# A change to a kernel

A Trainium2 kernel in Tile. Each change is traced through the code before it is run; then its result is given, and at the end why.

## The inputs

From the reference program:

~~~python
kernel_name = 'mk_xattn_ffn_d2_seqx_r8_1f17cd'
~~~

The reference program's inputs, by name, type and shape:

~~~text
x: float32 [8, 128, 512]
ctx_4096: float32 [8, 128, 512]
mask_1x1xSxS2_ff0: float32 [1, 1, 128, 128]
L0_xattn_Wq: float32 [512, 512]
L0_xattn_bq: float32 [512]
L0_xattn_Wk: float32 [512, 512]
L0_xattn_bk: float32 [512]
L0_ffn_W: float32 [512, 512]
L0_ffn_b: float32 [512]
L0_ffn_A: float32 [64, 512]
L0_ffn_B: float32 [512, 64]
L0_ffn_gate_w: float32 [4, 512]
L0_ffn_gate_b: float32 [4]
L1_xattn_q_proj_w: float32 [4096, 512]
L1_xattn_k_proj_w: float32 [1024, 512]
L1_xattn_v_proj_w: float32 [1024, 512]
L1_xattn_o_proj_w: float32 [512, 4096]
L1_xattn_q_norm_w: float32 [128]
L1_xattn_k_norm_w: float32 [128]
L1_ffn_gate_w: int32 [512, 1792]
L1_ffn_gate_z: int32 [4, 1792]
L1_ffn_gate_s: float32 [4, 1792]
L1_ffn_up_w: int32 [512, 1792]
L1_ffn_up_z: int32 [4, 1792]
L1_ffn_up_s: float32 [4, 1792]
L1_ffn_down_w: int32 [1792, 512]
L1_ffn_down_z: int32 [14, 512]
L1_ffn_down_s: float32 [14, 512]
~~~

## The kernel

This version passes the check below. Parts that the changes do not touch are left out, as marked.

~~~python
import math
from contextlib import ExitStack, nullcontext
import concourse.bass as bass
import concourse.tile as tile
from concourse import mybir
from concourse.masks import make_identity
from concourse._compat import with_exitstack
F32 = mybir.dt.float32
F32R = mybir.dt.float32r
I32 = mybir.dt.int32
AF = mybir.ActivationFunctionType
ALU = mybir.AluOpType
AX = mybir.AxisListType
PSUM = bass.MemoryType.PSUM
P = 128
D = 512
KT = D // P
NB = 8
HB = 4
TOK = HB * P
NG = 8
NREP = 4
HD = 128
SQ = 32
NQ = P // SQ
IC = 1792
NI = IC // P
LN_EPS = 1e-5
RMS_EPS = 1e-5
def f32(ap):
    return ap.bitcast(F32)
@with_exitstack
def tile_layers(ctx: ExitStack, tc: tile.TileContext, t, out: bass.AP):
    nc = tc.nc
    def pool(stack, name, bufs, space=None, side="left"):
        kw = {"side": side}
        if space is not None:
            kw["space"] = space
        return stack.enter_context(tc.tile_pool(name=name, bufs=bufs, reuse_waits="tile", **kw))
# ... lines 40 to 43 left out
    dram = ctx.enter_context(tc.tile_pool(name="dram", bufs=1, space=bass.MemoryType.DRAM))
    ident = const.tile([P, P], F32, name="ident")
    make_identity(nc, ident)
    nhalf = const.tile([P, 16], F32, name="nhalf")
    nc.vector.memset(nhalf, -0.5)
    def split_pool(h, lo, src):
        nc.gpsimd.tensor_scalar(h, src, 1.0, 1.0, ALU.mult, ALU.mult)
        nc.gpsimd.tensor_tensor(lo, src, f32(h), ALU.subtract)
    def split_fast(h, lo, src):
        nc.scalar.copy(h, src)
        nc.vector.tensor_tensor(lo, src, f32(h), ALU.subtract)
    def split_both(h, lo, src):
        nc.scalar.copy(h, src)
        nc.gpsimd.tensor_tensor(lo, src, f32(h), ALU.subtract)
    def load_split(dram_ap, h, lo, split, n=D):
        s = stage.tile([P, D], F32, name="wstage")
        nc.sync.dma_start(s[:, :n], dram_ap)
        split(h, lo, s[:, :n])
    def mm3(o, ah, al, bh, bl, start, stop):
        nc.tensor.matmul(o, ah, bl, start=start, stop=False)
        nc.tensor.matmul(o, ah, bh, start=False, stop=False)
        nc.tensor.matmul(o, al, bh, start=False, stop=stop)
    def layernorm_stats(x, keep=None):
        st = small.tile([P, 6], F32, name="bnst")
        nc.vector.bn_stats(st, x)
        mv, rstd = keep or (small.tile([P, 2], F32, name="mv"), small.tile([P, 1], F32, name="rstd"))
        nc.vector.bn_aggr(mv, st)
        nc.gpsimd.tensor_scalar(rstd, mv[:, 1:2], 1.0, LN_EPS, ALU.mult, ALU.add)
        nc.gpsimd.tensor_tensor(rstd, rstd, nhalf[:, 0:1], ALU.pow)
        return mv, rstd
    def layernorm_x(x, stats=None):
        mv, rstd = stats or layernorm_stats(x)
        xn = stage.tile([P, D], F32, name="xn", bufs=2)
        nc.vector.tensor_scalar(xn, x, mv[:, 0:1], rstd, ALU.subtract, ALU.mult)
        return xn
    def layernorm_t(xn, nh, nl, cols, ps_tr, extra=None):
        tp = ps_tr.tile([P, KT, P], F32, name="tr")
        for k in range(KT):
            nc.tensor.transpose(tp[:, k, :], xn[:, k * P : (k + 1) * P], ident)
        if nh is not None:
            layernorm_cut(tp, nh, nl, cols, extra)
        return tp
    def layernorm_cut(tp, nh, nl, cols, extra=None):
        nc.scalar.copy(nh[:, :, cols], tp)
        nc.vector.tensor_tensor(nl[:, :, cols], tp, f32(nh[:, :, cols]), ALU.subtract)
        if extra is not None:
            nc.scalar.copy(extra[:, :, cols], tp)
    def layernorm_T(hf, ps_tr, extra=None, keep=None):
        nh = big.tile([P, KT, TOK], F32R, name="xnT_h")
        nl = big.tile([P, KT, TOK], F32R, name="xnT_l")
        for b in range(HB):
            st = keep and layernorm_stats(xs[hf][:, b, :], keep(b))
            layernorm_t(layernorm_x(xs[hf][:, b, :], st), nh, nl, slice(b * P, (b + 1) * P), ps_tr, extra)
        return nh, nl
    xs = [const.tile([P, HB, D], F32, name=f"xs{hf}") for hf in range(2)]
    NE = 5
    skv = ctx.enter_context(ExitStack())
    cpool = pool(skv, "cpool", 1, side="right")
    kvp = pool(skv, "kvp", 2, side="right")
# ... lines 103 to 105 left out
    cTh = [cpool.tile([P, KT, TOK], F32R, name=f"cT_h{hf}") for hf in range(2)]
    cTl = [cpool.tile([P, KT, TOK], F32R, name=f"cT_l{hf}") for hf in range(2)]
# ... lines 108 to 113 left out
    def tile_w0(nm):
        wts[nm] = tuple(
            w0.tile([P, KT, D], F32R, name=("wkf0_" if nm == "WkT" else "wq0_") + p) for p in "hl"
        )
    tile_w0("WqT")
    tile_w0("WkT")
    mvk = w0.tile([P, NB, 2], F32, name="mvk")
    rsk = w0.tile([P, NB], F32, name="rsk")
    vcol = w0.tile([P, KT], F32, name="vcol")
    ucol = w0.tile([P, KT], F32, name="ucol")
    usum = w0.tile([P, 1], F32, name="usum")
    trow = w0.tile([P, NB], F32, name="trow")
    def load_w0(nm, split):
        h, lo = wts[nm]
        for k in range(KT):
            load_split(t[nm][k * P : (k + 1) * P, :], h[:, k, :], lo[:, k, :], split)
    b0 = w0.tile([P, D], F32, name="b0")
    gb = w0.tile([P, 4], F32, name="gb")
    ag = w0.tile([P, KT, 68], F32, name="ag")
    bTh, bTl = (w0.tile([P, D], F32R, name=f"bT_{p}") for p in "hl")
    scale0 = 1.0 / math.sqrt(D)
    def proj_T(w, src, bias, dst, then=None):
        for j in range(KT):
            ps = ps_mm.tile([P, TOK], F32, name="mm")
            cols = slice(j * P, (j + 1) * P)
            for k in range(KT):
                mm3(
                    ps, w[0][:, k, cols], w[1][:, k, cols], src[0][:, k, :], src[1][:, k, :],
                    k == 0, k == KT - 1,
                )
            nc.scalar.activation(dst[:, j, :], ps, AF.Identity, bias=bias[:, j : j + 1])
            if then is not None:
                then(j)
    def dot(junk, a, b, o):
        nc.vector.scalar_tensor_tensor(junk, a, 1.0, b, ALU.mult, ALU.mult, accum_out=o)
    def layer0(hf):
# ... lines 150 to 152 left out
        for b in range(hf * HB, (hf + 1) * HB):
            w = stage.tile([P, D], F32, name="wstage")
            dot(w, xt[:, b - hf * HB, :], u_bc, trow[:, b : b + 1])
        tm = small.tile([P, HB], F32, name="tm")
# ... lines 157 to 159 left out
        sp = ps_s.tile([P, HB, P], F32, name="s")
# ... lines 161 to 166 left out
        nm = small.tile([P, HB], F32, name="nm")
        nc.vector.tensor_reduce(nm, sp, AX.X, ALU.max, negate=True)
        nms = l0.tile([P, HB], F32, name="nms")
# ... lines 170 to 172 left out
        pr = l0.tile([P, HB, P], F32, name="p0")
        sm = small.tile([P, HB], F32, name="sm")
# ... lines 175 to 179 left out
        rs = small.tile([P, HB], F32, name="rs")
        nc.vector.reciprocal(rs, sm)
        yield
        tp = ps_tr.tile([P, HB, P], F32, name="tr")
        for b in range(HB):
            nc.tensor.transpose(tp[:, b, :], pr[:, b, :], ident)
        pTh = l0.tile([P, HB, P], F32R, name="p0T")
        pTl = l0.tile([P, HB, P], F32, name="p0").bitcast(F32R)
        nc.scalar.copy(pTh, tp)
        nc.vector.tensor_tensor(pTl, tp, f32(pTh), ALU.subtract)
        for b in range(HB):
            ch, cl = (l0.tile([P, D], F32R, name=f"cn_{p}", bufs=1) for p in "hl")
            load_split(t["ctx"][hf * HB + b], ch, cl, split_pool)
            ps = ps_mm.tile([P, D], F32, name="mm")
# ... lines 194 to 198 left out
        xf = l0.tile([P, KT, TOK], F32, name="qx", bufs=2)
# ... lines 200 to 203 left out
        agp = ps_s.tile([P, HB, P], F32, name="s")
# ... lines 205 to 210 left out
        gs = l0.tile([P, HB, 4], F32, name="gs")
# ... lines 212 to 214 left out
        gm = l0.tile([P, HB], F32, name="gm")
        nc.vector.tensor_reduce(gm, gs, AX.X, ALU.max)
        ge = l0.tile([P, HB, 4], F32, name="ge")
        nc.vector.tensor_tensor(ge, gs, gm.unsqueeze(2).to_broadcast([P, HB, 4]), ALU.subtract)
        nc.scalar.activation(ge, ge, AF.Exp)
        gsum = l0.tile([P, HB], F32, name="gsum")
# ... lines 221 to 223 left out
        top = l0.tile([P, HB], F32, name="top")
        nc.vector.tensor_reduce(top, ge, AX.X, ALU.max)
        rtop = l0.tile([P, HB], F32, name="rtop")
        nc.vector.reciprocal(rtop, top)
        fac = l0.tile([P, HB, 4], F32, name="fac")
        nc.vector.tensor_tensor(fac[:, :, 0], top, rtop, ALU.mult)
        hi = l0.tile([P, HB, 4], F32, name="ghi")
        lo_ = l0.tile([P, HB, 4], F32, name="glo")
# ... lines 232 to 241 left out
        hm = l0.tile([P, HB, P], F32, name="p0")
# ... lines 243 to 252 left out
        tp = ps_tr.tile([P, HB, P], F32, name="tr")
        for b in range(HB):
            nc.tensor.transpose(tp[:, b, :], hm[:, b, :], ident)
        hmT = l0.tile([P, HB, P], F32R, name="p0T")
        nc.scalar.copy(hmT, tp)
        wh, wl = wts["WT"]
        for b in range(HB):
            cols = slice(b * P, (b + 1) * P)
            ps = ps_mm.tile([P, D], F32, name="mm")
# ... lines 262 to 266 left out
    def rms_factor(ssq, n, kind):
        ms = small.tile([P, 4], F32, name="ms" + kind)
        nc.gpsimd.tensor_scalar(ms[:, :n], ssq, 1.0 / HD, RMS_EPS, ALU.mult, ALU.add)
        r = small.tile([P, 4], F32, name="rr" + kind)
        nc.gpsimd.tensor_tensor(r[:, :n], ms[:, :n], nhalf[:, :n], ALU.pow)
        return r
    wqn = const.tile([P, HD], F32, name="wqn")
    wkn = const.tile([P, HD], F32, name="wkn")
    kT_d, v_d = {}, {}
    for g in range(NG):
        for hf in range(2):
            kT_d[g, hf] = dram.tile([P, NQ, HB * SQ], F32, name=f"kT_d{g}_{hf}")
            v_d[g, hf] = dram.tile([2, P, HB * HD], F32, name=f"v_d{g}_{hf}")
    kvw, kvo = {}, {}
    def kv_load(g):
        wst = kvw[g] = kvp.tile([P, KT, 2 * HD], F32, name="wkv", bufs=1)
        nc.sync.dma_start(wst, t["kvT"][g].rearrange("(k p) n -> p k n", p=P))
    def kv_cut(g):
        wst = kvw[g]
        wh, wl = kvw[g] = tuple(kvp.tile([P, KT, 2 * HD], F32R, name=f"wkv_{p}") for p in "hl")
        for k in range(KT):
            split_fast(wh[:, k, :], wl[:, k, :], wst[:, k, :])
    def kv_part(g, hf, b0_, ps=None):
        wh, wl = kvw[g]
        if b0_ == 0:
            kvo[g, hf] = (
                kvp.tile([P, HB, HD], F32, name="kn", bufs=1),
                kvp.tile([P, HB, HD], F32R, name="vh"),
                kvp.tile([P, HB, HD], F32R, name="vl"),
            )
        kn, vh, vl = kvo[g, hf]
        if ps is None:
            ps = ps_kv.tile([P, 2, 2 * HD], F32, name="kv")
            for i in range(2):
                cols = slice((b0_ + i) * P, (b0_ + i + 1) * P)
                for k in range(KT):
                    mm3(
                        ps[:, i, :], cTh[hf][:, k, cols], cTl[hf][:, k, cols], wh[:, k, :], wl[:, k, :],
                        k == 0, k == KT - 1,
                    )
            both = [(slice(b0_, b0_ + 2), ps)]
            ps = [ps[:, i, :] for i in range(2)]
        else:
            both = [(slice(b0_ + i, b0_ + i + 1), ps[i].unsqueeze(1)) for i in range(2)]
        ssq = small.tile([P, 2], F32, name="kssq")
        for i in range(2):
            junk = small.tile([P, HD], F32, name="junk", bufs=2)
            nc.scalar.activation(junk, ps[i][:, 0:HD], AF.Square, accum_out=ssq[:, i : i + 1])
        for bs, pp in both:
            nc.scalar.copy(vh[:, bs, :], pp[:, :, HD:])
            nc.vector.tensor_tensor(vl[:, bs, :], pp[:, :, HD:], f32(vh[:, bs, :]), ALU.subtract)
        rk = rms_factor(ssq, 2, "k")
        for i in range(2):
            nc.vector.scalar_tensor_tensor(
                kn[:, b0_ + i, :], ps[i][:, 0:HD], rk[:, i : i + 1], wkn, ALU.mult, ALU.mult
            )
    def kv_out(g, hf):
        kn, vh, vl = kvo.pop((g, hf))
        nc.sync.dma_start(v_d[g, hf][0], f32(vh).rearrange("p b d -> p (b d)"))
        nc.sync.dma_start(v_d[g, hf][1], f32(vl).rearrange("p b d -> p (b d)"))
        kb = kvp.tile([P, NQ, HB, SQ], F32, name="kT", bufs=1)
        nc.vector.transpose(
            kb.rearrange("p j b a -> p b j a"), kn.rearrange("p b (j c) -> p b j c", c=SQ)
        )
        nc.sync.dma_start(kT_d[g, hf], kb.rearrange("p j b a -> p j (b a)"))
    def kv_group(g):
        kv_load(g)
        kv_cut(g)
        for hf in range(2):
            for b0_ in (0, 2):
                kv_part(g, hf, b0_)
            kv_out(g, hf)
    c_st = [l0.tile([P, KT, TOK], F32, name="k0T", bufs=2) for _ in range(2)]
    wk_st, wq_st = (l0.tile([P, KT, D], F32, name="qx", bufs=2) for _ in range(2))
    bq_bc, bk_bc = (l0.tile([P, D], F32R, name=f"cn_{p}", bufs=1).bitcast(F32) for p in "hl")
    wkT_st = big.tile([P, KT, D], F32, name="xnT_h")
    wqT_st = big.tile([P, KT, D], F32, name="xnT_l")
    xnT0 = [tuple(big.tile([P, KT, TOK], F32R, name=f"xnT_{p}") for p in "hl") for _ in range(1)]
    u_d = dram.tile([1, D], F32, name="u_d")
    qTs0 = [None, None]
    def load_c(hf, k):
        nc.sync.dma_start(c_st[hf][:, k, :], t["ctxT"][k * P : (k + 1) * P, hf * TOK : (hf + 1) * TOK])
    def stats(b):
        layernorm_stats(xs[b // HB][:, b % HB, :], (mvk[:, b, :], rsk[:, b : b + 1]))
    xnb0 = {}
    def normed(b):
        xnb0[b] = layernorm_x(xs[b // HB][:, b % HB, :], (mvk[:, b, :], rsk[:, b : b + 1]))
    def turned(b):
        xnb0[b] = layernorm_t(xnb0[b], None, None, None, ps_tr)
    def cut0(b):
        layernorm_cut(xnb0[b], *xnT0[b // HB], slice(b % HB * P, (b % HB + 1) * P))
    def turns(b):
        turned(b)
        cut0(b)
    def times(w_st, b_bc, k):
        nc.gpsimd.tensor_tensor(w_st[:, k, :], w_st[:, k, :], b_bc, ALU.mult)
    def column(w_st, col, k):
        nc.scalar.activation(w_st[:, k, :], w_st[:, k, :], AF.Identity, accum_out=col[:, k : k + 1])
    with tc.manual_schedule():
        w0_st = kvw[0] = kvp.tile([P, KT, 2 * HD], F32, name="wkv", bufs=1)
# ... lines 367 to 369 left out
        nc.sync.dma_start(wqn, t["qnw"].to_broadcast([P, HD]))
        nc.sync.dma_start(wkn, t["knw"].to_broadcast([P, HD]))
        for k in range(KT):
            rows = slice(k * P, (k + 1) * P)
            nc.sync.dma_start(wq_st[:, k, :], t["Wq"][rows, :])
            nc.sync.dma_start(wk_st[:, k, :], t["Wk"][rows, :])
        for b in range(HB):
            nc.sync.dma_start(xs[0][:, b, :], t["x"][b])
        nc.sync.dma_start(bq_bc, t["bq"].to_broadcast([P, D]))
        wh, wl = kvw[0] = tuple(kvp.tile([P, KT, 2 * HD], F32R, name=f"wkv_{p}") for p in "hl")
        banks = [ps_kv.tile([P, 2, 2 * HD], F32, name="kv")[:, 0, :] for _ in range(3)]
        banks.append(ps_s.tile([P, HB, P], F32, name="s")[:, 0:2, :].rearrange("p a b -> p (a b)"))
        for k in range(KT):
            split_fast(wh[:, k, :], wl[:, k, :], w0_st[:, k, :])
            split_fast(cTh[0][:, k, :], cTl[0][:, k, :], c_st[0][:, k, :])
            for b, ps in enumerate(banks):
                cols = slice(b * P, (b + 1) * P)
                mm3(ps, cTh[0][:, k, cols], cTl[0][:, k, cols], wh[:, k, :], wl[:, k, :], k == 0, k == KT - 1)
        kv_load(1)
        for k in range(KT):
            nc.sync.dma_start(wkT_st[:, k, :], t["WkT"][k * P : (k + 1) * P, :])
        for b in range(HB):
            nc.sync.dma_start(xs[1][:, b, :], t["x"][HB + b])
        for k in range(KT):
            load_c(1, k)
        nc.sync.dma_start(bk_bc, t["bk"].to_broadcast([P, D]))
        for k in range(KT):
            nc.sync.dma_start(wqT_st[:, k, :], t["WqT"][k * P : (k + 1) * P, :])
        wq_, wk_ = wts["WqT"], wts["WkT"]
        for k in range(KT):
            split_fast(wq_[0][:, k, :], wq_[1][:, k, :], wq_st[:, k, :])
            (split_both if k > 1 else split_fast)(wk_[0][:, k, :], wk_[1][:, k, :], wk_st[:, k, :])
        mh, ml = wts["M"] = tuple(l0.tile([P, KT, D], F32, name="qx", bufs=2).bitcast(F32R) for _ in range(2))
        def product(j, ks):
            if ks[0] == 0:
                pm[j] = ps_mm.tile([P, D], F32, name="mm")
            cols = slice(j * P, (j + 1) * P)
            for k in ks:
                mm3(pm[j], wq_[0][:, k, cols], wq_[1][:, k, cols], wk_[0][:, k, :], wk_[1][:, k, :], k == 0, k == KT - 1)
        def product_cut(j):
            split_fast(mh[:, j, :], ml[:, j, :], pm[j])
        pm = {}
        product(0, range(KT))
        nc.vector.scalar_tensor_tensor(wkn, wkn, 1.0 / math.sqrt(HD), wqn, ALU.mult, ALU.mult)
        for b0_ in (0, 2):
            kv_part(0, 0, b0_, banks[b0_ : b0_ + 2])
        stats(0)
        stats(1)
        product_cut(0)
        product(1, range(KT))
        stats(2)
        stats(3)
        product_cut(1)
        product(2, range(KT))
        for b in range(2):
            normed(b)
        product(3, (0, 1))
        for b in range(2):
            turned(b)
        for k in range(KT):
            times(wkT_st, bq_bc, k)
        product(3, (2, 3))
        product_cut(2)
        cut0(0)
        normed(2)
        cut0(1)
        normed(3)
        turned(2)
        turned(3)
        kv_cut(1)
        cut0(2)
        product_cut(3)
        cut0(3)
        for k in range(KT):
            column(wkT_st, vcol, k)
        kv_out(0, 0)
        for b in range(HB):
            stats(HB + b)
        kv_part(1, 0, 0)
        qTs0[0], qTs0[1] = (w0.tile([P, KT, TOK], F32R, name="wkf0_" + p).bitcast(F32) for p in "hl")
        for k in range(KT):
            times(wqT_st, bk_bc, k)
            column(wqT_st, ucol, k)
        normed(HB)
        normed(HB + 1)
        def second_context(k):
            split_both(cTh[1][:, k, :], cTl[1][:, k, :], c_st[1][:, k, :])
        proj_T(wts["M"], xnT0[0], vcol, qTs0[0], second_context)
        nc.sync.dma_start(u_d.rearrange("o (k p) -> p (o k)", p=P), ucol)
        xnT0.append(tuple(big.tile([P, KT, TOK], F32R, name=f"xnT_{p}") for p in "hl"))
        turns(HB)
        normed(HB + 2)
        turns(HB + 1)
        normed(HB + 3)
        u_bc = l0.tile([P, HB, P], F32R, name="p0T").bitcast(F32).rearrange("p b c -> p (b c)")
        nc.sync.dma_start(u_bc, u_d.to_broadcast([P, D]))
        turns(HB + 2)
        turns(HB + 3)
    proj_T(wts["M"], xnT0[1], vcol, qTs0[1])
    nc.vector.tensor_reduce(usum, u_bc, AX.X, ALU.add)
    A, B = layer0(0), layer0(1)
    nc.sync.dma_start(b0, t["ffn_b"].to_broadcast([P, D]))
    nc.sync.dma_start(gb, t["gate_b"].to_broadcast([P, 4]))
    nc.sync.dma_start(ag, t["agT"].rearrange("p (k r) -> p k r", r=68))
    bs = stage.tile([P, D], F32, name="wstage")
# ... lines 475 to 486 left out
    kv_part(1, 0, 2)
    kv_out(1, 0)
    for b0_ in (0, 2):
        kv_part(0, 1, b0_)
    kv_out(0, 1)
    for b0_ in (0, 2):
        kv_part(1, 1, b0_)
    kv_out(1, 1)
    for g in range(2, 4):
        kv_group(g)
    s0.close()
    sg_sb = const.tile([P, NI, KT], F32, name="sg_sb")
    su_sb = const.tile([P, NI, KT], F32, name="su_sb")
    sd_sb = const.tile([P, KT, NI], F32, name="sd_sb")
# ... lines 501 to 507 left out
    mask_sb = wk.tile([P, NQ, P], F32, name="mask_sb", bufs=1)
    MS = ("gate", "up", "down")
    zc = wk.tile([P, len(MS), NI, D // SQ], F32, name="zc", bufs=1)
# ... lines 511 to 518 left out
    NU = NG * NB
# ... lines 520 to 523 left out
    def load_dma(kind, v, k):
        g = wsets[v][0]
        w = staged[kind, v, k] = pst.tile([P, D], F32, name="wst")
        if kind == "q":
            src = t["qpT"][k * P : (k + 1) * P, g * D : (g + 1) * D]
        else:
            src = t["opT"][(g * NREP + k) * HD : (g * NREP + k + 1) * HD, :]
        nc.sync.dma_start(w, src)
    def wo_tiles(v):
        return tuple(pwo.tile([P, D], F32R, name=f"wo{v % 2}_{p}") for p in "hl")
    def load_cut(kind, v, k):
        if (kind, v, k) in ready:
            h, lo = ready[kind, v, k]
        else:
            h, lo = wo_tiles(v) if kind == "o" else (pwq.tile([P, D], F32R, name=f"wq_{p}") for p in "hl")
        src = staged.pop((kind, v, k))
        nc.scalar.copy(h, src)
        (nc.gpsimd if v else nc.vector).tensor_tensor(lo, src, f32(h), ALU.subtract)
        (wq if kind == "q" else wo)[v, k] = (h, lo)
    def k_load(g, hf):
        kTt[g, hf] = pk.tile([P, NQ, HB, SQ], F32, name="kT")
        nc.sync.dma_start(
            kTt[g, hf].rearrange("p i b a -> p i (b a)"), kT_d[g, hf].rearrange("(i c) j e -> (c j) i e", c=SQ)
        )
    def v_load(g, hf):
        for i, (d, p) in enumerate(((vht, "h"), (vlt, "l"))):
            d[g, hf] = pv.tile([P, HB, HD], F32R, name=f"v{p}")
            nc.sync.dma_start(
                f32(d[g, hf]).rearrange("p b d -> p (b d)"), v_d[g, hf][i].rearrange("(j c) e -> c j e", j=NQ)
            )
    def q_mm(u, ks):
        j, i = divmod(u, HB)
        v, cols = wset[j], slice(i * P, (i + 1) * P)
        nh, nl = xn1[blocks[j][1]]
        if ks[0] == 0:
            qps[u] = ps_q.tile([P, D], F32, name="mm")
        for k in ks:
            mm3(qps[u], nh[:, k, cols], nl[:, k, cols], *wq[v, k], k == 0, k == KT - 1)
    def q_ssq(u):
        ssq = qss[u] = small.tile([P, NREP], F32, name="qssq")
        for r in range(NREP):
            junk = wk.tile([P, HD], F32, name="junkq", bufs=1)
            nc.scalar.activation(
                junk, qps[u][:, r * HD : (r + 1) * HD], AF.Square, accum_out=ssq[:, r : r + 1]
            )
    def q_rms(u):
        rqs[u] = rms_factor(qss.pop(u), NREP, "q")
    def q_turn(u):
        q = wk.tile([P, NREP, HD], F32, name="q", bufs=1)
        nc.vector.tensor_tensor(
            q, qps.pop(u).rearrange("p (r d) -> p r d", d=HD),
            rqs.pop(u).unsqueeze(2).to_broadcast([P, NREP, HD]), ALU.mult,
        )
        qb = qbs[u] = wk.tile([P, NQ, NREP, SQ], F32, name="qb", bufs=1)
        nc.vector.transpose(
            qb.rearrange("p j r a -> p r j a"), q.rearrange("p r (j c) -> p r j c", c=SQ)
        )
    def write(src, name):
        d = dram.tile([P, NQ, NREP * SQ], F32, name=name)
        nc.sync.dma_start(d, src.rearrange("p j i a -> p j (i a)"))
        return d
    def read(dst, d):
        nc.sync.dma_start(dst, d.rearrange("(i c) j e -> (c j) i e", c=SQ))
    def q_write(u):
        q_d[u] = write(qbs.pop(u), f"q_d{u}")
    def q_read(u):
        qTs[u] = wk.tile([P, NQ, NREP * SQ], F32, name="qT", bufs=6)
        read(qTs[u], q_d[u])
    def s_mm(u):
        j, i = divmod(u, HB)
        sp = sps[u] = ps_s.tile([P, NQ, P], F32, name="s")
        for r in range(NQ):
            nc.tensor.matmul(
                sp[:, r, :], qTs[u][:, r, :], kTt[blocks[j]][:, :, i, :], start=True, stop=True
            )
    def s_max(u):
        sp = sps[u]
        nc.vector.tensor_tensor(sp, sp, mask_sb, ALU.add)
        nms[u] = small.tile([P, NQ], F32, name="nm")
        nc.vector.tensor_reduce(nms[u], sp, AX.X, ALU.max, negate=True)
    def s_exp(u):
        pr = prs[u] = ppr.tile([P, NQ, P], F32, name="pr")
        sm = sms[u] = small.tile([P, NQ], F32, name="sm")
        for r in range(NQ):
            nc.scalar.activation(
                pr[:, r, :], sps[u][:, r, :], AF.Exp, bias=nms[u][:, r : r + 1], accum_out=sm[:, r : r + 1]
            )
    def s_norm(u):
        rs = small.tile([P, NQ], F32, name="rs")
        nc.vector.reciprocal(rs, sms[u])
        pr = prs[u]
        nc.gpsimd.tensor_tensor(pr, pr, rs.unsqueeze(2).to_broadcast([P, NQ, P]), ALU.mult)
    def p_turn(u):
        pb = pbs[u] = wk.tile([P, NQ, NQ, SQ], F32, name="pb", bufs=1)
        nc.vector.transpose(
            pb.rearrange("p j i a -> p i j a"), prs.pop(u).rearrange("p i (j c) -> p i j c", c=SQ)
        )
    def p_write(u):
        p_d[u] = write(pbs.pop(u), f"p_d{u}")
    def p_read(u):
        tps[u] = wk.tile([P, NREP, P], F32, name="pT")
        read(tps[u], p_d[u])
    def p_cut(u):
        ph, pl = pTs[u] = tuple(pat.tile([P, NREP, P], F32R, name=f"pT_{p}") for p in "hl")
        nc.scalar.copy(ph, tps[u])
        nc.gpsimd.tensor_tensor(pl, tps[u], f32(ph), ALU.subtract)
    def av_mm(u):
        j, i = divmod(u, HB)
        av = avs[u] = ps_o.tile([P, NQ, P], F32, name="o")
        vh, vl = vht[blocks[j]][:, i, :], vlt[blocks[j]][:, i, :]
        ph, pl = pTs[u]
        nc.tensor.matmul(av, vl, ph, start=True, stop=False)
        nc.tensor.matmul(av, vh, ph, start=False, stop=False)
        nc.tensor.matmul(av, vh, pl, start=False, stop=True)
    def av_hi(u):
        aTs[u] = tuple(pat.tile([P, NREP, P], F32R, name=f"aT_{p}") for p in "hl")
        nc.scalar.copy(aTs[u][0], avs[u])
    def av_cut(u):
        if u not in aTs:
            av_hi(u)
        ah, al = aTs[u]
        nc.vector.tensor_tensor(al, avs[u], f32(ah), ALU.subtract)
    def o_mm(u):
        j, i = divmod(u, HB)
        ah, al = aTs[u]
        po = pos[u] = ps_o.tile([P, D], F32, name="o")
        for r in range(NREP):
            wh, wl = wo[wset[j], r]
            nc.tensor.matmul(po, ah[:, r, :], wl, start=r == 0, stop=False)
            nc.tensor.matmul(po, ah[:, r, :], wh, start=False, stop=False)
        for r in range(NREP):
            nc.tensor.matmul(po, al[:, r, :], wo[wset[j], r][0], start=False, stop=r == NREP - 1)
    def o_add(u):
        j, i = divmod(u, HB)
        x = xs[blocks[j][1]][:, i, :]
        nc.vector.tensor_tensor(x, pos[u], x, ALU.add)
    wint = {
        (m, c): dram.tile([P, D], F32, name=f"wint_{m}{c}") for m in ("gate", "up", "down") for c in range(NI)
    }
    def int_dma(m, c):
        wi = staged[m, c] = wk.tile([P, NREP, P], F32, name="qT", bufs=6).bitcast(I32).rearrange("p r c -> p (r c)")
        nc.sync.dma_start(wi, t[m + "_w"][c * P : (c + 1) * P, :])
    def int_sub(m, c):
        z = wk.tile([P, NREP, HD], F32, name="q", bufs=1).rearrange("p r d -> p (r d)")
        nc.vector.transpose(
            z.rearrange("p (b a) -> p b a", a=SQ),
            zc[:, MS.index(m), c, :].unsqueeze(2).to_broadcast([P, D // SQ, SQ]),
        )
        wi = staged.pop((m, c))
        wf = wi.bitcast(F32)
        nc.scalar.copy(wf, wi)
        nc.gpsimd.tensor_tensor(wi.bitcast(F32R), wf, z, ALU.subtract)
        staged[m, c] = wf
    def int_store(m, c):
        nc.sync.dma_start(wint[m, c], staged.pop((m, c)))
    early, et = {}, {}
    def spare(p):
        return pwq.tile([P, D], F32R, name=f"wq_{p}")
    def early_w(m, c):
        et[m, c] = spare("h" if m == "gate" else "l")
        nc.sync.dma_start(f32(et[m, c]), wint[m, c])
    def early_unit(m, g, c):
        i = len(fill)
        p, n = {"q": (ps_q, "mm"), "s": (ps_s, "s"), "t": (ps_tr, "tr"), "o": (ps_o, "o")}[BANKS[-1 - i]]
        ps = p.tile([P, D], F32, name=n)
        nh, nl = xn2[0]
        w = et[m, c][:, g * P : (g + 1) * P]
        nc.tensor.matmul(ps, w, nl[:, g, :], start=True, stop=False)
        nc.tensor.matmul(ps, w, nh[:, g, :], start=False, stop=True)
        s = (sg_sb if m == "gate" else su_sb)[:, c, g : g + 1]
        if i == 3:
            et[m, c, g] = wk.tile([P, NQ, NREP, SQ], F32, name="qb", bufs=1).rearrange("p j r a -> p (j r a)")
            nc.scalar.activation(et[m, c, g], ps, AF.Copy, scale=s)
            return
        if g % 2 == 0:
            et[m, c, g] = wk.tile([P, NREP, P], F32, name="qT", bufs=6).rearrange("p r c -> p (r c)")
            nc.scalar.activation(et[m, c, g], ps, AF.Copy, scale=s)
            return
        d = et[m, c, g - 1]
        if m == "gate" and g == 1:
            a2 = wk.tile([P, NREP, HD], F32, name="q", bufs=1).rearrange("p r d -> p (r d)")
            nc.scalar.activation(a2, ps, AF.Copy, scale=s)
            nc.gpsimd.tensor_tensor(d, d, a2, ALU.add)
        else:
            nextV.append(lambda: nc.vector.scalar_tensor_tensor(d, ps, s, d, ALU.mult, ALU.add))
        if g == KT - 1:
            nextS.append((m, c))
    def early_sum(m, c):
        nc.gpsimd.tensor_tensor(et[m, c, 0], et[m, c, 0], et[m, c, 2], ALU.add)
    def early_tanh(c):
        early[c] = fth.tile([P, TOK], F32, name="the")
        nc.scalar.activation(early[c], et["gate", c, 0], AF.Tanh, scale=0.5)
    def early_gate(c):
        nc.vector.scalar_tensor_tensor(early[c], early[c], 1.0, et["gate", c, 0], ALU.add, ALU.mult)
    def early_up(c):
        nc.vector.scalar_tensor_tensor(early[c], early[c], 0.5, et["up", c, 0], ALU.mult, ALU.mult)
    def first_o(k):
        nc.scalar.copy(wo[0, k][0], staged["o", 0, k])
    def first_rest(k):
        h, lo = wo[0, k]
        (nc.vector if k in (1, 2) else nc.gpsimd).tensor_tensor(lo, staged.pop(("o", 0, k)), f32(h), ALU.subtract)
    tasks = {}
    def at(n, kind, fn, *a):
        tasks.setdefault((n, kind), []).append((fn, a))
    cuts = {("q", 1): (-6, -5, -4, 0), ("q", 8): (45, 48, 51, 52), ("o", 6): (44, 45, 46, 47), ("o", 7): (48, 49, 50, 51)}
# ... lines 729 to 732 left out
    for n, kind, v, k in sorted(order):
        at(n, "cut", load_cut, kind, v, k)
        at(max(n - (1 if (kind, v) == ("o", 1) else 2), -7), "load", load_dma, kind, v, k)
    for k in range(KT):
        at(k // 2 - 3, "load", load_dma, "o", 0, k)
        at(-1, "cut", first_o, k)
        at(-1, "cut2" if k in (1, 2) else "cut1", first_rest, k)
    for j, (g, hf) in enumerate(blocks[1:], 1):
        at(HB * j - 6, "load", k_load, g, hf)
        at(HB * j - 5, "load", v_load, g, hf)
    for i in range(3 * NI):
        m, c = MS[i % 3], i // 3
        at(i * 4 // 3, "int", int_dma, m, c)
        at(i * 4 // 3 + 1, "sub", int_sub, m, c)
        at(i * 4 // 3 + 2, "store", int_store, m, c)
    for c in range(NE):
        for m in ("gate", "up"):
            at(NU - 8 + c, "load", early_w, m, c)
    fill = [(m, g, c) for c in range(NE) for m in ("gate", "up") for g in range(KT)]
    nextV, nextS, nextG = [], [], []
    def early_act():
        for m, c in nextG:
            if m == "gate":
                early_tanh(c)
    def early_add():
        for fn in nextV:
            fn()
        nextV.clear()
    def early_vec():
        early_add()
        for m, c in nextG:
            (early_gate if m == "gate" else early_up)(c)
        nextG.clear()
    def early_pool():
        for m, c in nextS:
            early_sum(m, c)
        nextG.extend(nextS)
        nextS.clear()
    def fillers(count):
        for _ in range(count):
            early_unit(*fill.pop(0))
    def norm_stats(b):
        xst[b] = layernorm_stats(xs[b // HB][:, b % HB, :])
    def norm_x(b):
        xnb[b] = layernorm_x(xs[b // HB][:, b % HB, :], xst[b])
    def norm_turn(b):
        hf, i = divmod(b, HB)
        if i == 0:
            xn2[hf] = tuple(big.tile([P, KT, TOK], F32R, name=f"xnT_{p}") for p in "hl")
        xnb[b] = layernorm_t(xnb[b], None, None, None, ps_tr)
    def norm_cut(b):
        hf, i = divmod(b, HB)
        layernorm_cut(xnb[b], *xn2[hf], slice(i * P, (i + 1) * P))
    BANKS = "qtsq" "tqst" "qtsq" "tqst" "qtss" "qqst" "qssq" "sqso" "qsoq" "soqs"
# ... lines 787 to 790 left out
    HEAD = ["load", "int", (5, q_read), "store", (2, p_read), "kv0", (0, av_cut)]
    ROUND = HEAD + [
# ... lines 793 to 796 left out
    ENTRY = [
# ... lines 798 to 802 left out
    LN = HEAD + [
# ... lines 804 to 808 left out
    LATE = HEAD + [
# ... lines 810 to 815 left out
    LAST = HEAD + [
# ... lines 817 to 819 left out
    def round_(n):
        seq = ROUND
        if n in (-2, -1):
            seq = ENTRY
        if n >= NU - 3 * HB:
            seq = LN
        if n >= NU - 7:
            seq = LATE
            at(n, "fill0", fillers, 0 if n == NU - 7 else 3)
            at(n, "fill1", fillers, 4 if n == NU - 7 else 1)
        if n > NU - HB:
            seq = LAST
        for it in seq:
            if callable(it):
                it()
            elif isinstance(it, str):
                for fn, a in tasks.get((n, it), []):
                    fn(*a)
            elif it[1] in (norm_stats, norm_x, norm_turn, norm_cut):
                if n + it[0] in norms:
                    it[1](norms[n + it[0]])
            elif 0 <= n + it[0] < NU:
                it[1](n + it[0], *it[2:])
# ... lines 843 to 864 left out
    with tc.manual_schedule():
# ... lines 866 to 871 left out
        at(-7, "kv0", kv_cut, NG - 1)
        at(-2, "kv", kv_part, NG - 1, 1, 2)
        at(-2, "kvout", kv_out, NG - 1, 1)
        def entry_done():
            nonlocal fth, pwo, pat, ps_tr, ps_o
            skv.close()
            fth = pool(ctx, "fth", NE, side="right")
            pwo = pool(l1s, "pwo", 4, side="right")
            pat = pool(l1s, "pat", 2, side="right")
            ps_tr = pool(l1s, "ps_tr1", 2, PSUM)
            ps_o = pool(l1s, "ps_o", 2, PSUM)
            for k in range(KT):
                ready["o", 1, k] = wo_tiles(1)
            for k in range(KT):
                wo[0, k] = wo_tiles(0)
        fth = pwo = pat = ps_o = None
        at(-1, "kv0", entry_done)
        for n in range(-7, NU):
            round_(n)
# ... lines 891 to 914 left out
    acc = fa.tile([P, KT, 2, TOK], F32, name="acc")
    def weights(m, c):
        wf = fw.tile([P, D], F32R, name=f"wf_{m}")
        nc.sync.dma_start(f32(wf), wint[m, c])
        return wf
    def unit(eng, wf, g, rhs, s, dst, first, hs=(0, 1)):
        ps = ps_f.tile([P, 2, TOK], F32, name="f")
        w = wf[:, g * P : (g + 1) * P]
        for hf in hs:
            rh, rl = rhs(hf)
            nc.tensor.matmul(ps[:, hf, :], w, rl, start=True, stop=False)
            nc.tensor.matmul(ps[:, hf, :], w, rh, start=False, stop=True)
        sl = slice(hs[0], hs[-1] + 1)
        ps, dst = ps[:, sl, :], dst[:, sl, :]
        if first:
            nc.scalar.activation(dst, ps, AF.Copy, scale=s)
        elif eng == "P":
            nc.vector.scalar_tensor_tensor(ps, ps, s, dst, ALU.mult, ALU.add)
            return ps
        elif eng == "A":
            a2 = fa.tile([P, 2, TOK], F32, name="tmp", bufs=4)[:, sl, :]
            nc.scalar.activation(a2, ps, AF.Copy, scale=s)
            nc.gpsimd.tensor_tensor(dst, dst, a2, ALU.add)
        else:
            nc.vector.scalar_tensor_tensor(dst, ps, s, dst, ALU.mult, ALU.add)
    def late(c):
        return nc.vector if c == ORDER[-1] else nc.gpsimd
    hts, wfs, gu, ths, upf = {}, {}, {}, {}, {}
    def up_unit(m, g, c):
        s_sb = sg_sb if m == "gate" else su_sb
        if g == 0:
            wfs[m] = weights(m, c)
        one = c == ORDER[-1] or m == "up" and c not in ORDER[:3]
        a = 0 if one else g - g % 2
        if g == a:
            gu[m, g] = fp.tile([P, 2, TOK], F32, name=f"{m}{g}", bufs=2)
        upf[c] = unit(
            "P" if one and (m, g) == ("up", KT - 1) else "V", wfs[m], g, lambda hf: (xn2[hf][0][:, g, :], xn2[hf][1][:, g, :]),
            s_sb[:, c, g : g + 1], gu[m, a], g == a, (1,) if c < NE else (0, 1),
        )
    def part(ap, c):
        return ap[:, 1:, :] if c < NE else ap
    def merge(m, c):
        a, b = (part(gu[m, g], c) for g in (0, 2))
        late(c).tensor_tensor(a, a, b, ALU.add)
    def silu(c):
        ga = part(gu["gate", 0], c)
        ths[c] = fh.tile([P, 2, TOK], F32, name="th", bufs=3)
        th = part(ths[c], c)
        nc.scalar.activation(th, ga, AF.Silu)
    def gated(c):
        th = hts[c] = ths.pop(c)
        up = upf.pop(c)
        nc.vector.tensor_tensor(part(th, c), part(th, c), part(gu["up", 0], c) if up is None else up, ALU.mult)
    def cast(c):
        th = hts[c]
        hh, hl = (fh.tile([P, 2, TOK], F32R, name=f"h_{p}") for p in "hl")
        if c < NE and c != ORDER[-1]:
            nc.scalar.copy(hh[:, 0, :], early[c])
        nc.scalar.copy(part(hh, c), part(th, c))
        hts[c] = (th, hh, hl)
    def rest(c):
        th, hh, hl = hts[c]
        if c < NE and c != ORDER[-1]:
            late(c).tensor_tensor(hl[:, 0, :], early[c], f32(hh[:, 0, :]), ALU.subtract)
        late(c).tensor_tensor(part(hl, c), part(th, c), part(f32(hh), c), ALU.subtract)
    def on_act(c):
        i = ORDER.index(c)
        return (1, 3) if c >= NE else (3,)
    def down_unit(o, c, hs=None, eng=None):
        if o == 0 and hs != (1,):
            wfs["down", c] = weights("down", c)
        hh, hl = first_h if hs == (0,) else hts[c][1:]
        if eng is None:
            eng = "A" if o in on_act(c) else "V"
        unit(
            eng, wfs["down", c], o, lambda hf: (hh[:, hf, :], hl[:, hf, :]),
            sd_sb[:, o, c : c + 1], acc[:, o], c == ORDER[0], hs or (0, 1),
        )
    first_h = []
    def first_half():
        c = ORDER[-1]
        first_h.extend(fh.tile([P, 1, TOK], F32R, name=f"h1_{p}", bufs=1) for p in "hl")
        nc.scalar.copy(first_h[0][:, 0, :], early[c])
        nc.gpsimd.tensor_tensor(first_h[1][:, 0, :], early[c], f32(first_h[0][:, 0, :]), ALU.subtract)
    ORDER = [c for i in range(NE - 1) for c in (NE + i, i + 1)] + list(range(2 * NE - 1, NI)) + [0]
    DOWN = iter([(o, c) for c in ORDER[:-1] for o in (0, 1, 3, 2)])
    def emit(seq, i):
        c = ORDER[i] if i < NI else NI
        for it in seq.split():
            k, j = it[0], it[1:]
# ... lines 1006 to 1026 left out
    ET = mybir.EngineType
    with tc.manual_schedule(engines={ET.PE, ET.DVE, ET.Activation, ET.Pool}):
        c = ORDER[-1]
        def downs(engs):
            for e in engs:
                down_unit(*next(DOWN), eng=e)
        gated(ORDER[-2])
        up_unit("gate", 0, c)
        up_unit("gate", 1, c)
        cast(ORDER[-2])
        rest(ORDER[-2])
        downs("A")
        up_unit("gate", 2, c)
        up_unit("gate", 3, c)
        downs("V")
        up_unit("up", 0, c)
        silu(c)
        up_unit("up", 1, c)
        downs("VA")
        up_unit("up", 2, c)
        up_unit("up", 3, c)
        gated(c)
        cast(c)
        downs("V")
        rest(c)
        downs("AVV")
        def turn(hf, b, engs):
            xt = xs[hf]
            tp = ps_f.tile([P, 2, TOK], F32, name="f")
            for i in range(2):
                cols = slice((b + i) * P, (b + i + 1) * P)
                for o in range(KT):
                    nc.tensor.transpose(tp[:, i, o * P : (o + 1) * P], acc[:, o, hf, cols], ident)
            for i, e in enumerate(engs):
                x = xt[:, b + i, :]
                if e == "A":
                    a2 = fa.tile([P, 2, TOK], F32, name="tmp", bufs=4)[:, 0, :]
                    nc.scalar.copy(a2, tp[:, i, :])
                    nc.gpsimd.tensor_tensor(x, a2, x, ALU.add)
                else:
                    nc.vector.tensor_tensor(x, tp[:, i, :], x, ALU.add)
                nc.sync.dma_start(out[hf * HB + b + i], x)
        for o, e in zip(range(KT), "VAVV"):
            down_unit(o, c, (1,), e)
        turn(0, 0, "AV")
        turn(0, 2, "AV")
        turn(1, 0, "AV")
        turn(1, 2, "VV")
def kernel(**inputs):
    import numpy as np
    import concourse.bacc as bacc
    from concourse.bass_utils import run_bass_kernel_spmd
    g = {k: np.asarray(v) for k, v in inputs.items()}
    kp = g["L1_xattn_k_proj_w"].T.reshape(D, NG, HD)
    vp = g["L1_xattn_v_proj_w"].T.reshape(D, NG, HD)
    lay = {
        "x": g["x"],
        "ctx": g["ctx_4096"],
        "ctxT": g["ctx_4096"].reshape(NB * P, D).T,
        "mask": g["mask_1x1xSxS2_ff0"].reshape(P, P),
        "WqT": g["L0_xattn_Wq"].T,
        "WkT": g["L0_xattn_Wk"].T,
        "Wq": g["L0_xattn_Wq"],
        "Wk": g["L0_xattn_Wk"],
        "bq": g["L0_xattn_bq"].reshape(1, D),
        "bk": g["L0_xattn_bk"].reshape(1, D),
        "WT": g["L0_ffn_W"].T,
        "ffn_b": g["L0_ffn_b"].reshape(1, D),
        "agT": np.concatenate([g["L0_ffn_A"], g["L0_ffn_gate_w"]]).reshape(68, KT, P).transpose(2, 1, 0).reshape(P, KT * 68),
        "BT": g["L0_ffn_B"].T,
        "gate_b": g["L0_ffn_gate_b"].reshape(1, 4),
        "qpT": g["L1_xattn_q_proj_w"].T,
        "kvT": np.concatenate([kp, vp], axis=2).transpose(1, 0, 2),
        "opT": g["L1_xattn_o_proj_w"].T,
        "qnw": g["L1_xattn_q_norm_w"].reshape(1, HD),
        "knw": g["L1_xattn_k_norm_w"].reshape(1, HD),
        "gate_w": g["L1_ffn_gate_w"].reshape(KT, P, NI, P).transpose(2, 1, 0, 3).reshape(NI * P, D),
        "gsT": g["L1_ffn_gate_s"].reshape(KT, NI, P).transpose(2, 1, 0).reshape(P, NI * KT),
        "up_w": g["L1_ffn_up_w"].reshape(KT, P, NI, P).transpose(2, 1, 0, 3).reshape(NI * P, D),
        "usT": g["L1_ffn_up_s"].reshape(KT, NI, P).transpose(2, 1, 0).reshape(P, NI * KT),
        "down_w": g["L1_ffn_down_w"],
        "dsT": g["L1_ffn_down_s"].reshape(NI, KT, P).transpose(2, 1, 0).reshape(P, KT * NI),
    }
    zs = [g[f"L1_ffn_{m}_z"].reshape(KT, NI, P).transpose(1, 0, 2).reshape(NI, D) for m in ("gate", "up")]
    zs.append(g["L1_ffn_down_z"])
    lay["zc"] = np.stack(zs).reshape(3, NI, D // SQ, SQ).transpose(3, 0, 1, 2).reshape(SQ, 3 * NI * D // SQ)
    lay = {k: np.ascontiguousarray(v) for k, v in lay.items()}
    nc = bacc.Bacc("TRN2", target_bir_lowering=False, num_devices=1)
    aps, arrays = {}, {}
    for k, a in lay.items():
        arrays[f"in_{k}"] = a
        aps[k] = nc.dram_tensor(f"in_{k}", a.shape, mybir.dt.from_np(a.dtype), kind="ExternalInput").ap()
    o = nc.dram_tensor("out_0", (NB, P, D), F32, kind="ExternalOutput").ap()
    with tile.TileContext(nc, schedule_with_timeline_sim=True) as tc:
        tile_layers(tc, aps, o)
    r = run_bass_kernel_spmd(nc, [arrays], core_ids=[0])
    return r.results[0]["out_0"]
~~~

## The check

Each version is built for the chip and then run in the instruction-level simulator with its race detector on. The run must end, and the outputs must be finite and agree with the reference within bounds. A version can fail by a data race, a semaphore race, a deadlock, NaN or inf, wrong values, a read of memory that it has not written, or a refusal by the build. The simulator fills memory that was never written with NaN and refuses most reads of bytes that still belong to an earlier tile. Tile gives a tile its slot at its first write; tiles of one tag take their slots in the order in which the code first writes them, while other ready work may be reordered; a deadlock over slots is found when the kernel is built.

## Change 1, to the kernel above

~~~diff
--- before.py
+++ after.py
@@ -281,11 +281,11 @@
     def kv_load(g):
         wst = kvw[g] = kvp.tile([P, KT, 2 * HD], F32, name="wkv", bufs=1)
         nc.sync.dma_start(wst, t["kvT"][g].rearrange("(k p) n -> p k n", p=P))
-    def kv_cut(g):
+    def kv_cut(g, split=split_fast):
         wst = kvw[g]
         wh, wl = kvw[g] = tuple(kvp.tile([P, KT, 2 * HD], F32R, name=f"wkv_{p}") for p in "hl")
         for k in range(KT):
-            split_fast(wh[:, k, :], wl[:, k, :], wst[:, k, :])
+            split(wh[:, k, :], wl[:, k, :], wst[:, k, :])
     def kv_part(g, hf, b0_, ps=None):
         wh, wl = kvw[g]
         if b0_ == 0:
@@ -358,21 +358,20 @@
     def turns(b):
         turned(b)
         cut0(b)
-    def times(w_st, b_bc, k):
-        nc.gpsimd.tensor_tensor(w_st[:, k, :], w_st[:, k, :], b_bc, ALU.mult)
-    def column(w_st, col, k):
-        nc.scalar.activation(w_st[:, k, :], w_st[:, k, :], AF.Identity, accum_out=col[:, k : k + 1])
+    def columns(w_st, b_bc, col):
+        for k in range(KT):
+            dot(w_st[:, k, :], w_st[:, k, :], b_bc, col[:, k : k + 1])
     with tc.manual_schedule():
         w0_st = kvw[0] = kvp.tile([P, KT, 2 * HD], F32, name="wkv", bufs=1)
         for k in range(KT):
             nc.sync.dma_start(w0_st[:, k, :], t["kvT"][0][k * P : (k + 1) * P, :])
             load_c(0, k)
-        nc.sync.dma_start(wqn, t["qnw"].to_broadcast([P, HD]))
-        nc.sync.dma_start(wkn, t["knw"].to_broadcast([P, HD]))
         for k in range(KT):
             rows = slice(k * P, (k + 1) * P)
             nc.sync.dma_start(wq_st[:, k, :], t["Wq"][rows, :])
             nc.sync.dma_start(wk_st[:, k, :], t["Wk"][rows, :])
+        nc.sync.dma_start(wqn, t["qnw"].to_broadcast([P, HD]))
+        nc.sync.dma_start(wkn, t["knw"].to_broadcast([P, HD]))
         for b in range(HB):
             nc.sync.dma_start(xs[0][:, b, :], t["x"][b])
         nc.sync.dma_start(bq_bc, t["bq"].to_broadcast([P, D]))
@@ -398,7 +397,7 @@
         wq_, wk_ = wts["WqT"], wts["WkT"]
         for k in range(KT):
             split_fast(wq_[0][:, k, :], wq_[1][:, k, :], wq_st[:, k, :])
-            (split_both if k > 1 else split_fast)(wk_[0][:, k, :], wk_[1][:, k, :], wk_st[:, k, :])
+            split_fast(wk_[0][:, k, :], wk_[1][:, k, :], wk_st[:, k, :])
         mh, ml = wts["M"] = tuple(l0.tile([P, KT, D], F32, name="qx", bufs=2).bitcast(F32R) for _ in range(2))
         def product(j, ks):
             if ks[0] == 0:
@@ -413,48 +412,40 @@
         nc.vector.scalar_tensor_tensor(wkn, wkn, 1.0 / math.sqrt(HD), wqn, ALU.mult, ALU.mult)
         for b0_ in (0, 2):
             kv_part(0, 0, b0_, banks[b0_ : b0_ + 2])
+        product(1, range(KT))
+        product_cut(0)
         stats(0)
         stats(1)
-        product_cut(0)
-        product(1, range(KT))
+        product(2, range(KT))
+        product_cut(1)
         stats(2)
         stats(3)
-        product_cut(1)
-        product(2, range(KT))
+        kv_cut(1, split_both)
+        product(3, range(KT))
         for b in range(2):
             normed(b)
-        product(3, (0, 1))
+        product_cut(2)
         for b in range(2):
-            turned(b)
-        for k in range(KT):
-            times(wkT_st, bq_bc, k)
-        product(3, (2, 3))
-        product_cut(2)
-        cut0(0)
-        normed(2)
-        cut0(1)
-        normed(3)
-        turned(2)
-        turned(3)
-        kv_cut(1)
-        cut0(2)
+            turns(b)
+        kv_out(0, 0)
+        kv_part(1, 0, 0)
+        for b in range(2, HB):
+            normed(b)
         product_cut(3)
-        cut0(3)
-        for k in range(KT):
-            column(wkT_st, vcol, k)
-        kv_out(0, 0)
+        for b in range(2, HB):
+            turns(b)
+        kv_part(1, 0, 2)
+        columns(wkT_st, bq_bc, vcol)
         for b in range(HB):
             stats(HB + b)
-        kv_part(1, 0, 0)
         qTs0[0], qTs0[1] = (w0.tile([P, KT, TOK], F32R, name="wkf0_" + p).bitcast(F32) for p in "hl")
-        for k in range(KT):
-            times(wqT_st, bk_bc, k)
-            column(wqT_st, ucol, k)
         normed(HB)
         normed(HB + 1)
         def second_context(k):
             split_both(cTh[1][:, k, :], cTl[1][:, k, :], c_st[1][:, k, :])
         proj_T(wts["M"], xnT0[0], vcol, qTs0[0], second_context)
+        columns(wqT_st, bk_bc, ucol)
+        kv_out(1, 0)
         nc.sync.dma_start(u_d.rearrange("o (k p) -> p (o k)", p=P), ucol)
         xnT0.append(tuple(big.tile([P, KT, TOK], F32R, name=f"xnT_{p}") for p in "hl"))
         turns(HB)
@@ -484,8 +475,6 @@
                 next(it)
             except StopIteration:
                 order.remove(it)
-    kv_part(1, 0, 2)
-    kv_out(1, 0)
     for b0_ in (0, 2):
         kv_part(0, 1, b0_)
     kv_out(0, 1)
@@ -677,6 +666,7 @@
     def int_store(m, c):
         nc.sync.dma_start(wint[m, c], staged.pop((m, c)))
     early, et = {}, {}
+    exps_done = False
     def spare(p):
         return pwq.tile([P, D], F32R, name=f"wq_{p}")
     def early_w(m, c):
@@ -710,13 +700,22 @@
             nextS.append((m, c))
     def early_sum(m, c):
         nc.gpsimd.tensor_tensor(et[m, c, 0], et[m, c, 0], et[m, c, 2], ALU.add)
+    whole = set()
     def early_tanh(c):
         early[c] = fth.tile([P, TOK], F32, name="the")
-        nc.scalar.activation(early[c], et["gate", c, 0], AF.Tanh, scale=0.5)
+        if exps_done:
+            whole.add(c)
+        nc.scalar.activation(
+            early[c], et["gate", c, 0], AF.Silu if exps_done else AF.Tanh, scale=1.0 if exps_done else 0.5
+        )
     def early_gate(c):
-        nc.vector.scalar_tensor_tensor(early[c], early[c], 1.0, et["gate", c, 0], ALU.add, ALU.mult)
+        if c not in whole:
+            nc.vector.scalar_tensor_tensor(early[c], early[c], 1.0, et["gate", c, 0], ALU.add, ALU.mult)
     def early_up(c):
-        nc.vector.scalar_tensor_tensor(early[c], early[c], 0.5, et["up", c, 0], ALU.mult, ALU.mult)
+        if c in whole:
+            nc.vector.tensor_tensor(early[c], early[c], et["up", c, 0], ALU.mult)
+        else:
+            nc.vector.scalar_tensor_tensor(early[c], early[c], 0.5, et["up", c, 0], ALU.mult, ALU.mult)
     def first_o(k):
         nc.scalar.copy(wo[0, k][0], staged["o", 0, k])
     def first_rest(k):
@@ -742,9 +741,10 @@
         at(HB * j - 5, "load", v_load, g, hf)
     for i in range(3 * NI):
         m, c = MS[i % 3], i // 3
-        at(i * 4 // 3, "int", int_dma, m, c)
-        at(i * 4 // 3 + 1, "sub", int_sub, m, c)
-        at(i * 4 // 3 + 2, "store", int_store, m, c)
+        n = 2 + i * 5 // 4
+        at(n, "int", int_dma, m, c)
+        at(n + 1, "sub", int_sub, m, c)
+        at(n + 2, "store", int_store, m, c)
     for c in range(NE):
         for m in ("gate", "up"):
             at(NU - 8 + c, "load", early_w, m, c)
@@ -887,6 +887,7 @@
         fth = pwo = pat = ps_o = None
         at(-1, "kv0", entry_done)
         for n in range(-7, NU):
+            exps_done = n > NU - HB
             round_(n)
         early_act()
         early_vec()
@@ -984,7 +985,7 @@
     def down_unit(o, c, hs=None, eng=None):
         if o == 0 and hs != (1,):
             wfs["down", c] = weights("down", c)
-        hh, hl = first_h if hs == (0,) else hts[c][1:]
+        hh, hl = first_h if hs == (0,) and c == ORDER[-1] else hts[c][1:]
         if eng is None:
             eng = "A" if o in on_act(c) else "V"
         unit(
@@ -1047,9 +1048,12 @@
         up_unit("up", 3, c)
         gated(c)
         cast(c)
-        downs("V")
+        down_unit(0, ORDER[-2], (0,), "A")
         rest(c)
-        downs("AVV")
+        for o, e in zip((1, 3, 2), "VAV"):
+            down_unit(o, ORDER[-2], (0,), e)
+        for o, e in zip((0, 1, 3, 2), "AVAV"):
+            down_unit(o, ORDER[-2], (1,), e)
         def turn(hf, b, engs):
             xt = xs[hf]
             tp = ps_f.tile([P, 2, TOK], F32, name="f")
@@ -1066,10 +1070,10 @@
                 else:
                     nc.vector.tensor_tensor(x, tp[:, i, :], x, ALU.add)
                 nc.sync.dma_start(out[hf * HB + b + i], x)
-        for o, e in zip(range(KT), "VAVV"):
-            down_unit(o, c, (1,), e)
         turn(0, 0, "AV")
-        turn(0, 2, "AV")
+        turn(0, 2, "AA")
+        for o in range(KT):
+            down_unit(o, c, (1,), "V")
         turn(1, 0, "AV")
         turn(1, 2, "VV")
 def kernel(**inputs):
~~~

### Trace

1. Hunks in order.
- `kv_cut` gains a `split` argument (tags `wkv`, `wkv_h/l`).
- `times` (Pool) and `column` (ScalarE) become `columns`, a VectorE `dot` in place on `wkT_st`/`wqT_st`, accumulating into `vcol`/`ucol`.
- The `wqn`/`wkn` loads move behind the `Wq`/`Wk` loads.
- All `wk_` splits use `split_fast`.
- The prologue is reordered (tags `mm`, `tr`, `kv`, `xn`, `xnT_*`, `kn`, `kT`), and `kv_part(1, 0, 2)` and `kv_out(1, 0)` move into it.
- `exps_done` and `whole` choose Silu or Tanh in `early_tanh`, `early_gate`, `early_up`.
- The int tasks move to `n = 2 + i * 5 // 4` (tag `qT`, 6 slots).
- `down_unit` picks `first_h` only for `ORDER[-1]`.
- In the tail, the down units of `ORDER[-2]` are split by half, and `turn(0, ..)` moves before the last units.

2. `kv_cut` callers. `at(-7, "kv0", kv_cut, NG - 1)` and `kv_group` use the default. `kv_cut(1, split_both)` reads `kvw[1]`, filled by `kv_load(1)` earlier. That DMA waits on the release of `w0_st`, whose readers are the earlier `split_fast` calls. The low half is a Pool subtract of SBUF operands, so PSUM is not touched. The `wkv_h/l` pairs are groups 0 and 1, two slots.

3. `columns`: is `dot(w_st[:, k, :], w_st[:, k, :], b_bc, col[:, k:k+1])` the same number? It forms w·1.0·b and accumulates over 512 elements, which is what multiply then Identity with `accum_out` gave. Output equals in0 exactly, element for element, so there is no shifted overlap. Both SBUF inputs are full 128-partition tiles starting in one quadrant, so the two-input hang condition of the Trainium skill's VectorE page does not arise. `bq_bc` and `bk_bc` are written by DMAs earlier in the block.

4. Who reads the columns? `vcol` is the bias in `proj_T(wts["M"], xnT0[0], vcol, ...)`, which follows `columns(wkT_st, bq_bc, vcol)`. `ucol` is read by the `u_d` DMA, which follows `columns(wqT_st, bk_bc, ucol)`. Both are written in full, k = 0..3. The printed lines show no leftover caller of `times` or `column`.

5. Tag `xnT_h/l`. First writes: the `wkT_st`/`wqT_st` DMAs, then `xnT0[0]` by `cut0(0)`, then `xnT0[1]` by `turns(HB)`. The third pair can take the first pair's slots once that pair is released. Its last accesses are the `columns` calls, both before `turns(HB)` on VectorE. Could `columns(wqT_st)` after `proj_T` come too late? `xnT0.append` stands after it, so no cycle forms.

6. Tag `mm`. Now `product(1)` is issued before `product_cut(0)`, so two are live. Then `product(2)` follows `product_cut(0)` (1 and 2 live), and `product(3)` follows `product_cut(1)` (2 and 3 live). Previously `product(3, (0, 1))` was written before `product_cut(2)`, again two live. The peak has not moved. `product_cut(3)` precedes `proj_T`, which needs all of `mh`, `ml` and fresh `mm` slots.

7. Engine orders in the prologue.
- TensorE: product 3, transposes 0 and 1, kv(1,0,0), transposes 2 and 3, kv(1,0,2), proj.
- VectorE: normed 0 and 1, cut of M row 2, cuts 0 and 1, kb transpose, kv(1,0,0) work, normed 2 and 3, cut of M row 3, cuts 2 and 3.
- ScalarE: kv_cut copies, M row 2, cuts, kv, M row 3, cuts.
- kv(1,0,0) needs the Pool remainders, which follow the `rms_factor` work of kv(0,0), stats work and the ScalarE copies.
- `xn` has 2 slots: `normed(2)` needs transpose 0, already ahead on TensorE; `normed(HB)` needs transpose 2, likewise.
- `tr` holds at most two at once, as when `turned(0)` and `turned(1)` preceded `cut0(0)`.
Every dependence points backwards in block order.

8. `kn` has one slot: `kv_out(0, 0)` now stands before `kv_part(1, 0, 0)`, and `kv_out(1, 0)` before `kv_part(0, 1, 0)`. Had `kv_out(0, 0)` stayed where it was, this would have locked; it moved. `vh`/`vl` have two: (0,0), (1,0), and (0,1) waits on the first's DMA, issued long before. `kT` has one slot; its second write waits on the earlier kT store on sync. `kv_part(1, 0, 2)` fills blocks 2 and 3 of `kvo[1, 0]` before `kv_out(1, 0)` pops it, and uses `cTh[0]`, complete since the opening loop. No printed second call remains.

9. `wqn`/`wkn` are still loaded before `scalar_tensor_tensor(wkn, wkn, ...)`. `qTs0` reuses `wkf0_*`, whose last readers are the `product(3)` matmuls; its first write is in `proj_T`.

10. Silu. Old: (tanh(g/2)+1)·g·0.5·up = silu(g)·up. New: Silu at scale 1.0, `early_gate` skipped, product with up, no 0.5. Can a unit mix the forms? `whole.add(c)` happens once, in `early_tanh(c)`; gate and up consult `whole`, not the flag, so a change of `exps_done` between them is harmless. Gate units of a c precede up units in `fill`, so up sees the decision. The flag is assigned in `tile_layers` itself (the `for n` loop), the scope that the closure reads. `early_act()` after the loop sees True. A table switch costs time only, since the ScalarE page of the Trainium skill says the back end puts a load before each activation that needs one.

11. Int tasks. i = 0..4 give n = 2, 3, 4, 5, 7; i = 41 gives 53, with sub at 54 and store at 55; formerly 54, 55, 56. The final rounds used are of sequences already used for these task kinds. At most one int starts per round.
Slots of `qT`: `HEAD` puts "int" before `q_read` before "store". In a run of four, the fourth int tile finds the previous two still held; the run's first was stored a round earlier. That makes three int tiles at most, as with old n = 0, 1, 2. The fourth int finds the first already stored, one round before. A q tile in a full run finds the q three rounds back already read, which the old rounds 0 to 2 also had. The first q after the gap finds an int tile stored the round before. No DMA waits on a store queued behind it.
`early_w` for c ≤ 4 loads from round 56; those stores (i ≤ 13) end by 20.

12. Tail units. `ORDER` is 5,1,6,2,7,3,8,4,9..13,0. `DOWN` has 52 entries; the remaining `downs("A")`, "V", "VA" take four, those of c = 12 on the old count (old 1+1+2+1+3 = 8). The four of c = 13 are now explicit: half 0 for o = 0,1,3,2, then half 1 for the same. `DOWN` is left with four unused entries, harmless. Weights: `o == 0 and hs != (1,)` loads 13 at the half-0 call; half 1 reuses it. `first_h` is bypassed for c = 13, so `hts[13][1:]` supplies `hh[:, 0, :]`, written by `cast(13)` and `rest(13)`. Every (o, half) of 13 is added once.

13. Tags in the tail. `f` is written only at index `hs` and evacuated through `sl`, so nothing unwritten is read. `tmp` with `[:, sl, :]` is the same. `cast(0)` still follows all units of 12, so the `h_*` population is as before; `rest(0)` on VectorE is ahead of the half-1 units of c = 0, its only users.

14. Moved `turn(0, ..)`. It reads `acc[:, o, 0, cols]`. Half 0 is complete when c = 12, 13 and c = 0's first half are in. The last is issued in `emit` (partly left out), where the old tail also had to get it, since it issued only `(1,)` for c = 0. The later `down_unit(o, c, (1,), "V")` touch half 1 only. "AA" copies PSUM by ScalarE and adds on Pool from SBUF, which is legal. `turn(1, ..)` follows the half-1 units.

15. Weighing. No fault was found. The riskiest new access is `kv_part(1, 0, 0)` writing the single `kn` slot inside the manual block, closed by `kv_out(0, 0)` just above it. Next is `turn(0, ..)` reading `acc` early, closed by the eight explicit units of c = 13. What remains is the unseen pool sizes and sequences. The forecast is that the version passes.

Verdict before the run: it passes the check (chance of passing: 88 in 100).

### Result

The version passed the check. It also gave the right result on a Trainium2 chip.

## Why change 1 passed

A near version deadlocked:

~~~text
DeadlockException: Deadlock detected!
Tile wkv_1701 (needed by I-1702, InstDMACopy from kernel.py::283) is waiting for a slot of tag 'wkv' (without tag= or offset=, a tile's tag is its name) of pool 'kvp' (bufs=1); all of that tag's slots are held by wkv_1521.
Tile kn_439 (needed by I-478, InstTensorScalarPtr from kernel.py::320) is waiting for a slot of tag 'kn' (without tag= or offset=, a tile's tag is its name) of pool 'kvp' (bufs=1); all of that tag's slots are held by kn_313.
[cut]
~~~

From that version to this one:

~~~diff
--- before.py
+++ after.py
@@ -428,4 +428,5 @@
         for b in range(2):
             turns(b)
+        kv_out(0, 0)
         kv_part(1, 0, 0)
         for b in range(2, HB):
@@ -434,5 +435,4 @@
         for b in range(2, HB):
             turns(b)
-        kv_out(0, 0)
         kv_part(1, 0, 2)
         columns(wkT_st, bq_bc, vcol)
~~~

The weakest place is the single slot of `kn` (`kvp.tile([P, HB, HD], F32, name="kn", bufs=1)`). `kv_part(0, 0, ...)` fills it. The change brings `kv_part(1, 0, 0)` forward, and its VectorE `scalar_tensor_tensor` is the first write of the next `kn`. The first tile's last reader is `nc.vector.transpose` in `kv_out(0, 0)`. The added `kv_out(0, 0)` directly before `kv_part(1, 0, 0)` puts that reader first in the manual order.

The near version had the reader after `kv_part(1, 0, 0)` and before `kv_part(1, 0, 2)`. Its message says that `kn_439` waits for tag `kn` (bufs=1), held by `kn_313`. `kn_313` is likely group 0's tile, and I-478 likely that first write. In the kept order, the write waits for a slot that only a later VectorE instruction frees. The `wkv_1701` entry is likely a load stuck behind the same stall; the message does not give that link. The slot count comes from the code, the failed wait from the message. The passing kernel before the change was protected by `kv_out(0, 0)` standing before its own `kv_part(1, 0, 0)`.

The same pairing holds later: `kv_out(1, 0)` precedes `kv_part(0, 1, 0)`. In the tail, all eight half units of `ORDER[-2]` precede `turn(0, 0, "AV")`.

The trace in hindsight. Step 8 decided it: it names the one `kn` slot and says that a `kv_out(0, 0)` left behind "would have locked", which the near version's message bears out. Recounted and right: int rounds 2, 3, 4, 5, 7 and 53 with its store at 55; early stores done by 20; 52 entries of `DOWN` with four unused. Steps 5, 6, 7, 9 and 13 rest partly on pool sizes that are left out, and step 11 also on unseen sequences and a ring order that no printed line states. Step 14 relies on `emit` for the first half of the last chunk. The pass settles those doubts for this build, and the correct chip result supports the output there.

To carry over. When work under a manual schedule is moved ahead, check for every one-slot tag it writes that the previous tile's last reader is issued before the new tile's first write, above all when both run on the same engine.
